# A change to a kernel

A Trainium2 kernel in raw Bass. Each change is traced through the code before it is run; then its result is given, and at the end why.

## The inputs

The reference program's inputs, by name, type and shape:

~~~text
x: float32 [6250, 256]
src: int32 [100000]
dst: int32 [100000]
L0_gnn_W_in: float32 [256, 256]
L0_gnn_b_in: float32 [256]
L0_gnn_W_agg: float32 [3, 256, 256]
L0_gnn_W_self: float32 [3, 256, 256]
L0_gnn_b_hid: float32 [3, 256]
L0_gnn_W_out: float32 [256, 256]
L0_gnn_b_out: float32 [256]
L0_ffn_router_w1: float32 [256, 128]
L0_ffn_router_b1: float32 [128]
L0_ffn_router_w2: float32 [128, 6]
L0_ffn_router_b2: float32 [6]
L0_ffn_expert_w1: float32 [6, 256, 256]
L0_ffn_expert_b1: float32 [6, 256]
L0_ffn_expert_w2: float32 [6, 256, 256]
L0_ffn_expert_b2: float32 [6, 256]
L0_ffn_expert_w3: float32 [6, 256, 256]
L0_ffn_expert_b3: float32 [6, 256]
~~~

## The kernel

This version passes the check below. Parts that the changes do not touch are left out, as marked.

~~~python
from contextlib import ExitStack
import concourse.bass as bass
from concourse import mybir
ACT = mybir.ActivationFunctionType
ALU = mybir.AluOpType
AX = mybir.AxisListType
F32 = mybir.dt.float32
F16 = mybir.dt.float16
I32 = mybir.dt.int32
P = 128
NODES = 6250
EDGES = 100000
C = 256
KC = C // P
LAYERS = 3
EXPERTS = 6
TOP_K = 2
EPS = 1e-5
NT = -(-NODES // P)
BODY = 7
BODIES = NT // BODY
PAIRS = [(0, 2), (2, 4), (4, 6), (6, 7)]
NPAIR = len(PAIRS)
COLS = 784
SLOTS = EDGES // P + NT + 3
RING = 17
STEPS = SLOTS // RING
HALF = 9
HALVES = [(0, HALF), (HALF, RING)]
AW = C + 1
PERM = 8
PW = SLOTS + 1
CUT = 512
SORT_STEPS = 28
PE_COLS = 448
SC_COLS = COLS - PE_COLS
SC_RING = SC_COLS // SORT_STEPS
SC_HALF = SC_RING // 2
# ... lines 39 to 44 stand in the diff
    return b % 2 if b < BODY - 1 else 2
T_BANK = [0, 1, 0, 1]
M_BANK = [2, 3, 4, 2]
G_BANK = [5, 6, 7, 5]
def t_freed(n, q):
    return n * NPAIR + (0 if q < 2 else q - 1)
def gnn_moe(nc, x, tgt, gat, w_in, b_in, w_agg, w_self, b_hid, w_out, b_out,
            r_w1, r_b1, r_w2, r_b2, e_w1, e_b1, e_w2, e_b2, e_w3, e_b3, out):
# ... lines 53 to 58 stand in the diff
        def sb(name, shape, dt=F32):
            return ctx.enter_context(nc.sbuf_tensor(name, shape, dt))
        def sem(name):
            return ctx.enter_context(nc.semaphore(name))
        banks = [ctx.enter_context(nc.psum_tensor(f"bank{k}", [P, CUT], F32)) for k in range(8)]
        acc = sb("acc", [P, NT * AW])
        selfp = sb("selfp", [P, NT * C])
        hT_all = sb("hT_all", [P, NT * C])
        gath = sb("gath", [P, RING * AW])
        onehot = sb("onehot", [P, RING * P])
        misc = sb("misc", [P, BODY * C])
        tables = sb("tables", [P, 2 * SLOTS])
        idx_ring = sb("idx_ring", [P, RING], I32)
        wg = sb("wg", [P, (LAYERS + 1) * KC * C])
        ws = sb("ws", [P, LAYERS * KC * C])
# ... lines 74 to 80 stand in the diff
        eps_t = sb("eps_t", [P, 1])
        rdeg = sb("rdeg", [P, NT])
        mv = sb("mv", [P, NT * 2])
        rstd = sb("rstd", [P, NT])
        nmr = sb("nmr", [P, NT])
        cnt = sb("cnt", [P, NT])
        base = sb("base", [P, NT])
        run_i = sb("run_i", [NT, 1], I32)
# ... lines 89 to 95 stand in the diff
        u_ring = gath[:, 0:BODY * C]
        g_ring = gath[:, BODY * C:2 * BODY * C]
        hT_ring = onehot[:, 0:BODY * C]
        u3 = u_ring.rearrange("p (t c) -> p t c", c=C)
# ... lines 100 to 135 left out
        dec_bi, dec_ci, scattered_recs = (v.bitcast(I32) for v in (dec_b, dec_c, dec_e))
        AFTER = 11 * COLS
        sc_slot, sc_rec, sc_temp, sc_pad = (
            selfp[:, AFTER + r * SC_COLS:AFTER + (r + 1) * SC_COLS].bitcast(I32) for r in range(4))
# ... lines 140 to 162 stand in the diff
        lg3, gt3, rk3, bt3 = (v.rearrange("p (t e) -> p t e", e=EXPERTS)
                              for v in (logits, gates, rank, beat))
        top3 = topv.unsqueeze(2)
        weights_in = sem("weights_in")
# ... lines 167 to 180 left out
        pos_added = sem("pos_added")
# ... lines 182 to 193 left out
        u_ready = sem("u_ready")
        t_done = sem("t_done")
        t_evac = sem("t_evac")
        m_done = sem("m_done")
        m_evac = sem("m_evac")
        g_done = sem("g_done")
        g_evac = sem("g_evac")
        g_stored = sem("g_stored")
        g_free = sem("g_free")
        h_kept = sem("h_kept")
# ... lines 204 to 206 left out
        gathered = [sem(f"gathered{b}") for b in range(RING)]
        ticks = {eng: sem(f"ticks_{name}")
# ... lines 209 to 216 left out
        ffn_weights = sem("ffn_weights")
        x_reloaded = sem("x_reloaded")
        y_loaded = sem("y_loaded")
        xy_used = sem("xy_used")
        x2_ready = sem("x2_ready")
        rh_done = sem("rh_done")
        rh_ready = sem("rh_ready")
        lg_done = sem("lg_done")
# ... lines 225 to 250 stand in the diff
            sp.dma_start(edge_s, gat.rearrange("(p c) -> p c", p=P)).then_inc(edges_in, 16)
            for i in range(BODIES):
                sp.dma_start(acc3[:, i * BODY:(i + 1) * BODY, 0:C],
# ... lines 254 to 262 left out
            sp.dma_start(wg4[:, LAYERS], w_out.rearrange("(k p) c -> p k c", p=P))\
                .then_inc(weights_in, 16)
            with nc.allow_non_contiguous_dma(reason="biases, one per partition"):
                sp.dma_start(bias_in[:, :], b_in.rearrange("(k p) -> p k", p=P))\
# ... lines 267 to 275 stand in the diff
                sp.wait_ge(g_stored, n * 16 + 16)
                sp.sem_inc(g_free, 1)
            sp.wait_ge(acc_zeroed, 1)
            by_slot = rec_dram[0:P * SLOTS, :].rearrange("(p c) a -> p (c a)", p=P)
            sp.dma_start(by_slot, acc[:, 0:SLOTS].bitcast(I32)).then_inc(table_cleared, 16)
# ... lines 281 to 286 left out
            with sp.Fori(0, LAYERS) as l:
                with sp.Fori(0, BODIES) as i:
                    store_g(i, l * BODIES + i + BODIES)
# ... lines 290 to 303 stand in the diff
            with sp.Fori(0, BODIES) as i:
                sp.wait_ge(xy_used, CREDIT + i)
# ... lines 306 to 314 stand in the diff
            pool.iota(iota_f[:, :], [[1, P]], base=0, channel_multiplier=0,
                      allow_small_or_imprecise_dtypes=True).then_inc(consts, 1)
            pool.iota(iota_h, [[1, PW]], base=0, channel_multiplier=0,
                      allow_small_or_imprecise_dtypes=True).then_inc(consts, 1)
            pool.memset(zeros[:, :], 0.0).then_inc(consts, 1)
            pool.memset(eps_t[:, :], EPS).then_inc(consts, 1)
            pool.memset(ones, 1.0).then_inc(consts, 1)
            pool.memset(ident[:, :], 0.0).then_inc(consts, 1)
            pool.wait_ge(consts, 6)
            pool.affine_select(out=ident[:, :], in_=ident[:, :], compare_op=ALU.not_equal, fill=1.0,
                               base=0, pattern=[[-1, P]], channel_multiplier=1).then_inc(consts, 1)
            pool.affine_select(out=lower, in_=ones, compare_op=ALU.is_gt, fill=0.0,
                               base=0, pattern=[[1, P]], channel_multiplier=-1).then_inc(consts, 1)
            pool.affine_select(out=lower_eq, in_=ones[:, 0:NT], compare_op=ALU.is_ge, fill=0.0,
                               base=0, pattern=[[1, NT]], channel_multiplier=-1).then_inc(consts, 1)
            def zero_sums(i, n):
                pool.wait_ge(u_ready, n * BODY + BODY)
                pool.tensor_copy(acc[:, bass.ds(i * (BODY * AW), BODY * AW)],
                                 zeros[:, 0:1].to_broadcast([P, BODY * AW])).then_inc(acc_zeroed, 1)
# ... lines 334 to 351 left out
            with pool.Fori(0, LAYERS) as l:
# ... lines 353 to 355 left out
                with pool.Fori(0, STEPS) as i:
                    n = l * STEPS + i
                    for b in range(RING):
# ... lines 359 to 362 left out
                        go(pool, summed, n * RING + (b + 1))
                        pool.indirect_dma_start(
                            gath3[:, b, 0:C], None, g_dram,
                            bass.IndirectOffsetOnAxis(ap=idx_ring[:, b:b + 1], axis=0))\
# ... lines 367 to 372 stand in the diff
            act.wait_ge(var_ready, 1)
            act.activation(rstd[:, :], mv3[:, :, 1], ACT.Sqrt, bias=eps_t[:, 0:1])\
                .then_inc(std_ready, 1)
            act.wait_ge(weights_in, 16 * (2 + 2 * LAYERS + 2))
            def evac_g(n):
                act.wait_ge(g_free, CREDIT + n)
                for q, (a, z) in enumerate(PAIRS):
                    act.wait_ge(g_done, NPAIR * n + (q + 1))
                    act.copy(g_ring[:, a * C:z * C], banks[G_BANK[q]][:, 0:(z - a) * C])\
                        .then_inc(g_evac, 1)
            def keep_h(i, n, ready):
                go(act, ready, CREDIT + NPAIR * n + NPAIR)
                act.copy(hT_all[:, bass.ds(i * (BODY * C), BODY * C)], hT_ring).then_inc(h_kept, 1)
# ... lines 386 to 388 left out
            with act.Fori(0, BODIES) as i:
                act.wait_ge(t_done, CREDIT + i * NPAIR)
                for b in range(BODY):
                    act.activation(u3[:, b], acc[:, bass.ds(i * (BODY * AW) + b * AW, C)],
                                   ACT.Identity, bias=nmr[:, bass.ds(i * BODY + b, 1)],
                                   scale=rstd[:, bass.ds(i * BODY + b, 1)]).then_inc(u_ready, 1)
# ... lines 395 to 407 left out
            def fill_half(h, step):
                ring = slice(h * SC_HALF, (h + 1) * SC_HALF)
                at = bass.ds(step * SC_RING + h * SC_HALF, SC_HALF)
# ... lines 411 to 420 left out
            with act.Fori(0, LAYERS) as l:
                act.wait_ge(h_kept, CREDIT + l * BODIES + BODIES)
                with act.Fori(0, STEPS) as i:
# ... lines 424 to 428 left out
                    act.copy(hT_self, hT_all[:, bass.ds(i * C, C)]).then_inc(selfT_ready, 1)
# ... lines 430 to 433 left out
                    act.copy(selfp[:, bass.ds(i * C, C)], banks[5][:, 0:C]).then_inc(self_evac, 1)
                with act.Fori(0, BODIES) as i:
                    n = l * BODIES + i + BODIES
                    act.wait_ge(h_kept, CREDIT + n)
                    for q, (a, z) in enumerate(PAIRS):
                        go(act, t_done, CREDIT + n * NPAIR + (q + 1))
                        for k in range(KC):
                            ins = act.activation(hr4[:, a:z, k],
                                                 by_tile(banks[T_BANK[q]], z - a)[:, :, k],
                                                 ACT.Relu, bias=bias_hid[:, bass.ds(l * KC + k, 1)])
                        ins.then_inc(t_evac, 1)
                    keep_h(i, n, t_evac)
                    evac_g(n)
            act.wait_ge(var_ready, 2)
# ... lines 448 to 458 stand in the diff
                for h in range(2):
                    act.wait_ge(rh_done, i * 2 + (h + 1))
                    act.activation(rhT[:, h * FH:(h + 1) * FH], banks[5 + h][:, 0:FH], ACT.Relu,
                                   bias=rb1).then_inc(rh_ready, 1)
# ... lines 463 to 481 stand in the diff
            pe.sem_inc(summed, RING)
            for semaphore in credited:
                pe.sem_inc(semaphore, CREDIT)
# ... lines 485 to 492 left out
            def transposes(n):
                for q, (a, z) in enumerate(PAIRS):
                    pe.wait_ge(u_ready, n * BODY + z)
                    pe.wait_ge(t_evac, CREDIT + t_freed(n, q))
                    for t in range(a, z):
                        for k in range(KC):
                            at = ((t - a) * KC + k) * P
                            ins = pe.transpose(banks[T_BANK[q]][:, at:at + P],
                                               u3[:, t, k * P:(k + 1) * P], ident[:, :])
                    ins.then_inc(t_done, 1)
# ... lines 503 to 517 left out
            with pe.Fori(0, BODIES) as i:
                transposes(i)
                for q, (a, z) in enumerate(PAIRS):
                    pe.wait_ge(t_evac, CREDIT + i * NPAIR + (q + 1))
                    pe.wait_ge(m_evac, CREDIT + i * NPAIR + (1 if q == 3 else 0))
                    for t in range(a, z):
                        for m in range(KC):
                            at = ((t - a) * KC + m) * P
# ... lines 526 to 536 left out
            with pe.Fori(0, PE_COLS // PERM) as i:
                for b in range(PERM):
                    pe.wait_ge(p_ready, i * PERM + (b + 2))
                    for part in range(2):
                        for k, (a, z) in enumerate(SPLIT):
                            ins = pe.matmul(banks[2 * part + k][:, 0:z - a], p_lo[:, b, part],
                                            p_hi[:, b, a:z], start=False, stop=False,
                                            skip_group_check=True)
# ... lines 545 to 578 left out
            pe.wait_ge(ffn_weights, 16 * FFN_LOADS)
            pe.wait_ge(g_evac, CREDIT + NPAIR * BODIES * (LAYERS + 1))
            with pe.Fori(0, BODIES) as i:
                n = i + (LAYERS + 1) * BODIES
                for q, (a, z) in enumerate(PAIRS):
                    pe.wait_ge(u_ready, n * BODY + z)
                    pe.wait_ge(t_evac, CREDIT + t_freed(n, q))
                    for t in range(a, z):
                        for k in range(KC):
                            at = (k * (z - a) + t - a) * P
                            ins = pe.transpose(banks[T_BANK[q]][:, at:at + P],
                                               f_ring[:, t, k * P:(k + 1) * P], ident[:, :])
                    ins.then_inc(t_done, 1)
                pe.wait_ge(t_evac, CREDIT + n * NPAIR + NPAIR)
                pe.wait_ge(rh_ready, CREDIT + i * 2)
# ... lines 594 to 600 stand in the diff
                pe.wait_ge(lg_evac, CREDIT + i)
                for t in range(BODY):
# ... lines 603 to 645 stand in the diff
            def link(ins):
                steps[0] += 1
                ins.then_inc(dve_step, 1)
                dve.wait_ge(dve_step, steps[0])
# ... lines 650 to 760 left out
            with dve.Fori(0, LAYERS) as l:
# ... lines 762 to 764 left out
                with dve.Fori(0, STEPS) as i:
                    n = l * STEPS + i
                    _, nodes = nc.values_load_multi_w_load_instructions(
                        slot_node[:, bass.ds(i * RING, RING)], engines=(mybir.EngineType.DVE,),
                        min_val=0, max_val=NT - 1,
                        skip_runtime_bounds_check_because="the table was cut to this range")
# ... lines 771 to 791 left out
                with dve.Fori(0, BODIES) as i:
                    n = l * BODIES + i + BODIES
                    dve.wait_ge(t_done, CREDIT + n * NPAIR)
                    for b in range(BODY):
                        nc.vector.scalar_tensor_tensor(
# ... lines 797 to 799 left out
                            ALU.mult, ALU.add).then_inc(u_ready, 1)
            dve.wait_ge(ffn_weights, 16 * FFN_LOADS)
            with dve.Fori(0, BODIES) as i:
                here = x2_all[:, bass.ds(i * BODY, BODY), :]
                dve.wait_ge(x_reloaded, i * 16 + 16)
                dve.wait_ge(y_loaded, i * 16 + 16)
                nc.vector.tensor_tensor(here, x_in, y_in, ALU.add).then_inc(xy_used, 1)
                dve.wait_ge(xy_used, CREDIT + i + 1)
# ... lines 808 to 810 left out
            dve.wait_ge(x2_ready, BODIES)
            row_stats(lambda t: x2_all[:, t])
            link(row_scales(2))
# ... lines 814 to 819 stand in the diff
                                            nmr[:, bass.ds(i * BODY + b, 1)],
                                            ALU.mult, ALU.add).then_inc(u_ready, 1)
                dve.wait_ge(lg_done, CREDIT + i + 1)
                nc.vector.tensor_tensor(lg3[:, bass.ds(i * BODY, BODY), :],
# ... lines 824 to 826 left out
                                        ALU.add).then_inc(lg_evac, 1)
            wide = top3.to_broadcast([P, NT, EXPERTS])
            dve.wait_ge(lg_evac, CREDIT + BODIES)
            link(nc.vector.tensor_reduce(topv, lg3, AX.X, ALU.max))
            nc.vector.tensor_tensor(gt3, lg3, wide, ALU.subtract).then_inc(soft_in, 1)
# ... lines 832 to 836 left out
            for o in range(EXPERTS):
# ... lines 838 to 843 left out
                if o < EXPERTS - 1:
                    r = EXPERTS - 1 - o
                    link(nc.vector.tensor_tensor(bt3[:, :, o + 1:],
                                                 gt3[:, :, o:o + 1].to_broadcast([P, NT, r]),
# ... lines 848 to 853 stand in the diff
            dve.wait_ge(soft_exp, 2)
            link(nc.vector.tensor_tensor(gates, gates, rank, ALU.mult))
# ... lines 856 to 882 stand in the diff
           L0_ffn_expert_b2, L0_ffn_expert_w3, L0_ffn_expert_b3):
    import numpy as np
    import concourse.bacc as bacc
# ... lines 886 to 912 left out
~~~

## The check

Each version is built for the chip and then run in the instruction-level simulator with its race detector on. The run must end, and the outputs must be finite and agree with the reference within bounds. A version can fail by a data race, a semaphore race, a deadlock, NaN or inf, wrong values, a read of memory that it has not written, or a refusal by the build. The simulator fills memory that was never written with NaN and refuses most reads of bytes that still belong to an earlier tile.

## Change 1, to the kernel above

~~~diff
--- before.py
+++ after.py
@@ -39,6 +39,15 @@
 assert PE_COLS % PERM == 0 and SC_COLS == SORT_STEPS * 2 * SC_HALF
 assert NT == BODIES * BODY == STEPS and SLOTS == STEPS * RING and COLS % PERM == 0
 FH = BODY * P // 2
+ITEMS = TOP_K * NT
+UNROLL = 8
+EHALF = UNROLL // 2
+ETILES = -(-(ITEMS + EXPERTS - 1) // UNROLL) * UNROLL
+ESTEPS = ETILES // UNROLL
+ROWS = TOP_K * NT * P
+EROW = 7
+WEXP = 3 * KC * C + 2 * KC + C
+WBUFS = 4
 def bank_of(b):
     return b % 4 if b < RING - 1 else 4
 def cum_of(b):
@@ -53,6 +62,10 @@
     g_dram = nc.dram_tensor("g_rows", [NT * P, C], F32, kind="Internal").ap()
     g_tiles = g_dram.rearrange("(t p) c -> p t c", p=P)
     rec_dram = nc.dram_tensor("records", [P * SLOTS + P * COLS, 1], I32, kind="Internal").ap()
+    f_dram = nc.dram_tensor("features", [NT * P, C], F32, kind="Internal").ap()
+    f_tiles = f_dram.rearrange("(t p) c -> p t c", p=P)
+    y_dram = nc.dram_tensor("expert_rows", [ROWS + ETILES * P, C], F32, kind="Internal").ap()
+    y_tiles = y_dram[0:ROWS, :].rearrange("(k t p) c -> p k t c", k=TOP_K, p=P)
     x_tiles = x.rearrange("(t p) c -> p t c", p=P)
     out_tiles = out.rearrange("(t p) c -> p t c", p=P)
     with ExitStack() as ctx:
@@ -74,7 +87,6 @@
         win = sb("win", [P, KC * C])
         bias_in = sb("bias_in", [P, KC])
         bias_hid = sb("bias_hid", [P, LAYERS * KC])
-        bias_e = sb("bias_e", [P, 2 * EXPERTS * KC])
         ident = sb("ident", [P, P])
         iota_f = sb("iota_f", [P, P])
         zeros = sb("zeros", [P, 1])
@@ -89,7 +101,6 @@
         run_j = sb("run_j", [NT, 1], I32)
         run_tiles = sb("run_tiles", [NT, 1])
         run_end = sb("run_end", [NT, 1])
-        w_body = sb("w_body", [P, BODY * EXPERTS])
         acc3 = acc[:, :].rearrange("p (t c) -> p t c", c=AW)
         gath3 = gath[:, :].rearrange("p (t c) -> p t c", c=AW)
         onehot3 = onehot[:, :].rearrange("p (t c) -> p t c", c=P)
@@ -140,23 +151,48 @@
         sc_ring = selfp[:, AFTER + 4 * SC_COLS:AFTER + 4 * SC_COLS + 2 * SC_RING].bitcast(I32)
         slot_ring, rec_ring = sc_ring[:, 0:SC_RING], sc_ring[:, SC_RING:2 * SC_RING]
         x2_all = selfp[:, :].rearrange("p (t c) -> p t c", c=C)
-        fT_all = hT_all[:, :].rearrange("p (k n) -> p k n", k=KC)
-        EW = KC * C
-        ew = acc[:, 0:EXPERTS * 3 * EW].rearrange("p (w e k c) -> p w e k c", w=3, e=EXPERTS, k=KC)
-        EXTRA = EXPERTS * 3 * EW
-        f_ring = acc[:, EXTRA:EXTRA + BODY * C].rearrange("p (t c) -> p t c", c=C)
-        rhT = acc[:, EXTRA + BODY * C:EXTRA + BODY * C + BODY * P]
-        h1T = gath[:, 0:BODY * C].rearrange("p (k n) -> p k n", k=KC)
-        h2T = gath[:, BODY * C:2 * BODY * C].rearrange("p (k n) -> p k n", k=KC)
+        experts = acc[:, 0:EXPERTS * WEXP]
+        ex3 = experts.rearrange("p (e c) -> p e c", e=EXPERTS)
+        f_ring = acc[:, EXPERTS * WEXP:EXPERTS * WEXP + BODY * C].rearrange("p (t c) -> p t c", c=C)
         x_in, y_in = u3, g3
-        be4 = bias_e[:, :].rearrange("p (w e k) -> p w e k", w=2, e=EXPERTS)
+        rhT = gath[:, 0:BODY * P]
+        f_in = [gath[:, b * C:(b + 1) * C] for b in range(UNROLL)]
+        y_out = [gath[:, (UNROLL + b) * C:(UNROLL + b + 1) * C] for b in range(UNROLL)]
+        taken = [0]
+        def room(words, parts=P):
+            a = taken[0]
+            taken[0] += words
+            assert taken[0] <= NT * C
+            return hT_all[0:parts, a:a + words]
+        fT_ring = hT_all[:, 0:BODY * C]
+        wbuf = [room(WEXP) for _ in range(WBUFS)]
+        fT, h1T, h2T = ([room(KC * P) for _ in range(2)] for _ in range(3))
+        item_lo = [room(P) for _ in range(EROW)]
+        item_hi = [room(ETILES) for _ in range(EROW)]
+        chosen, ranked = (room(EXPERTS * ITEMS) for _ in range(2))
+        ch3, ra3 = (v.rearrange("p (e j) -> p e j", e=EXPERTS) for v in (chosen, ranked))
+        item_no, eslot_lo, eslot_hi = (room(ITEMS) for _ in range(3))
+        eslot_i, etemp_i = (room(ITEMS).bitcast(I32) for _ in range(2))
+        gate = [room(NT) for _ in range(TOP_K)]
+        item_i, node_i, pad_i, etest_i = (room(ETILES).bitcast(I32) for _ in range(4))
+        pairs_in = hT_all[:, 0:4 * BODY * C].rearrange("p (b k t c) -> p b k t c", b=2, k=TOP_K, c=C)
         bout_t = onehot[:, 0:C]
         rw1 = onehot[:, C:C + KC * P].rearrange("p (k c) -> p k c", k=KC)
         rw2 = onehot[:, 2 * C:2 * C + EXPERTS]
         rb2 = onehot[:, 2 * C + EXPERTS:2 * C + 2 * EXPERTS]
         rb1 = onehot[:, 2 * C + 2 * EXPERTS:2 * C + 2 * EXPERTS + 1]
-        wT = onehot[0:EXPERTS, 3 * C:3 * C + BODY * P]
-        b3_t = onehot[0:EXPERTS, 3 * C + BODY * P:4 * C + BODY * P]
+        e_lower = onehot[:, 3 * C:3 * C + P]
+        e_ones = onehot[:, 3 * C + P:3 * C + 2 * P]
+        e_at = 3 * C + 2 * P
+        e_lower_eq, ecnt, ebase = (onehot[:, e_at + r * EXPERTS:e_at + (r + 1) * EXPERTS]
+                                   for r in range(3))
+        e_at += 3 * EXPERTS
+        node_ring, item_ring = (onehot[:, e_at + r * UNROLL:e_at + (r + 1) * UNROLL].bitcast(I32)
+                                for r in range(2))
+        e_at += 2 * UNROLL
+        e_past = onehot[0:EXPERTS, e_at:e_at + ETILES]
+        tile_expert = onehot[0:1, e_at + ETILES:e_at + 2 * ETILES].bitcast(I32)
+        e_wide = onehot[0:EXPERTS, e_at + 2 * ETILES:e_at + 2 * ETILES + P]
         NE = NT * EXPERTS
         logits, gates, rank, beat = (misc[:, r * NE:(r + 1) * NE] for r in range(4))
         topv = misc[:, 4 * NE:4 * NE + NT]
@@ -225,26 +261,46 @@
         lg_evac = sem("lg_evac")
         soft_in = sem("soft_in")
         soft_exp = sem("soft_exp")
-        w_ready = sem("w_ready")
-        wT_done = sem("wT_done")
-        wT_ready = sem("wT_ready")
-        h_done = sem("h_done")
-        h_evac = sem("h_evac")
+        f_stored = sem("f_stored")
+        f_free = sem("f_free")
+        e_consts = sem("e_consts")
+        ecnt_ready = sem("ecnt_ready")
+        experts_counted = sem("experts_counted")
+        e_sizes = sem("e_sizes")
+        ebase_sum = sem("ebase_sum")
+        item_ready = sem("item_ready")
+        item_used = sem("item_used")
+        tables_ready = sem("tables_ready")
+        rows_copied = sem("rows_copied")
+        items_copied = sem("items_copied")
+        fx_done = sem("fx_done")
+        fx_ready = sem("fx_ready")
+        words_ready = sem("words_ready")
+        h1_done = sem("h1_done")
+        h1_ready = sem("h1_ready")
+        h2_done = sem("h2_done")
+        h2_ready = sem("h2_ready")
         y_done = sem("y_done")
-        y_added = sem("y_added")
+        y_ready = sem("y_ready")
+        y_scattered = [sem(f"y_scattered{h}") for h in range(2)]
+        y_free = [sem(f"y_free{h}") for h in range(2)]
+        pairs_loaded = sem("pairs_loaded")
+        first_added = sem("first_added")
+        body_done = sem("body_done")
         out_stored = sem("out_stored")
         CREDIT = 1
-        credited = (pos_added, xy_used, t_done, t_evac, h_kept, g_free, self_done, lg_done, g_evac,
-                    m_evac, self_evac, rh_ready, lg_evac, h_evac, wT_done)
+        credited = (pos_added, f_free, y_free[0], y_free[1], xy_used, t_done, t_evac, h_kept, g_free, self_done, lg_done, g_evac,
+                    m_evac, self_evac, rh_ready, lg_evac, first_added, body_done)
         N_CONSTS = 9
-        FFN_EARLY = 3
-        FFN_LOADS = FFN_EARLY + 3 * EXPERTS + 5
+        FFN_LOADS = 5 * EXPERTS + 1 + 5
         SPLIT = ((0, CUT), (CUT, SLOTS))
-        WT_PARTS = ((0, 4), (4, BODY))
         block = ctx.enter_context(nc.Block())
         def go(eng, semaphore, value):
             eng.wait_ge(semaphore, value)
             eng.sem_inc(ticks[eng], 1)
+        def after(eng, semaphore, value):
+            if not isinstance(value, int) or value > 0:
+                eng.wait_ge(semaphore, value)
         @block.sync
         def _(sp):
             sp.dma_start(edge_t, tgt.rearrange("(p c) -> p c", p=P)).then_inc(edges_in, 16)
@@ -267,9 +323,6 @@
                     .then_inc(weights_in, 16)
                 sp.dma_start(bias_hid[:, :], b_hid.rearrange("l (k p) -> p (l k)", p=P))\
                     .then_inc(weights_in, 16)
-                for w, b in enumerate((e_b1, e_b2)):
-                    sp.dma_start(bias_e[:, w * EXPERTS * KC:(w + 1) * EXPERTS * KC],
-                                 b.rearrange("e (k p) -> p (e k)", p=P)).then_inc(ffn_weights, 16)
             def store_g(i, n):
                 sp.wait_ge(g_evac, CREDIT + NPAIR * n + NPAIR)
                 sp.dma_start(g_tiles[:, bass.ds(i * BODY, BODY), :], g3).then_inc(g_stored, 16)
@@ -290,14 +343,22 @@
             sp.wait_ge(acc_zeroed, BODIES * (LAYERS + 1))
             for w, src in enumerate((e_w1, e_w2, e_w3)):
                 for e in range(EXPERTS):
-                    sp.dma_start(ew[:, w, e], src[e].rearrange("(k p) c -> p k c", p=P))\
-                        .then_inc(ffn_weights, 16)
+                    sp.dma_start(ex3[:, e, w * KC * C:(w + 1) * KC * C]
+                                 .rearrange("p (k c) -> p k c", k=KC),
+                                 src[e].rearrange("(k p) c -> p k c", p=P)).then_inc(ffn_weights, 16)
+            with nc.allow_non_contiguous_dma(reason="biases, one per partition"):
+                for w, b in enumerate((e_b1, e_b2)):
+                    at = 3 * KC * C + w * KC
+                    for e in range(EXPERTS):
+                        sp.dma_start(ex3[:, e, at:at + KC], b[e].rearrange("(k p) -> p k", p=P))\
+                            .then_inc(ffn_weights, 16)
+            sp.dma_start(ex3[:, :, WEXP - C:WEXP], e_b3.unsqueeze(0).to_broadcast([P, EXPERTS, C]))\
+                .then_inc(ffn_weights, 16)
             sp.wait_ge(g_stored, 16 * BODIES * (LAYERS + 1))
             sp.wait_ge(h_kept, CREDIT + BODIES * (LAYERS + 1))
             sp.dma_start(rw1, r_w1.rearrange("(k p) c -> p k c", p=P)).then_inc(ffn_weights, 16)
             with nc.allow_non_contiguous_dma(reason="a bias, one per partition"):
                 sp.dma_start(rb1, r_b1.rearrange("(p a) -> p a", a=1)).then_inc(ffn_weights, 16)
-            sp.dma_start(b3_t, e_b3).then_inc(ffn_weights, 16)
             sp.dma_start(rw2, r_w2).then_inc(ffn_weights, 16)
             sp.dma_start(rb2, r_b2.unsqueeze(0).to_broadcast([P, EXPERTS])).then_inc(ffn_weights, 16)
             sp.dma_start(bout_t, b_out.unsqueeze(0).to_broadcast([P, C])).then_inc(ffn_weights, 16)
@@ -306,9 +367,30 @@
                 sp.dma_start(x_in, x_tiles[:, bass.ds(i * BODY, BODY), :]).then_inc(x_reloaded, 16)
                 sp.dma_start(y_in, g_tiles[:, bass.ds(i * BODY, BODY), :]).then_inc(y_loaded, 16)
             with sp.Fori(0, BODIES) as i:
-                sp.wait_ge(y_added, (i + 1) * (NPAIR * (EXPERTS + 1)) + NPAIR)
-                sp.dma_start(out_tiles[:, bass.ds(i * BODY, BODY), :],
-                             x2_all[:, bass.ds(i * BODY, BODY), :]).then_inc(out_stored, 16)
+                sp.wait_ge(u_ready, (i + (LAYERS + 1) * BODIES) * BODY + BODY)
+                sp.dma_start(f_tiles[:, bass.ds(i * BODY, BODY), :], f_ring).then_inc(f_stored, 16)
+                sp.wait_ge(f_stored, i * 16 + 16)
+                sp.sem_inc(f_free, 1)
+            with sp.Fori(0, ESTEPS) as i:
+                for h in range(2):
+                    sp.wait_ge(y_scattered[h], i * (16 * EHALF) + 16 * EHALF)
+                    sp.sem_inc(y_free[h], 1)
+            def load_pairs(i, b):
+                for k in range(TOP_K):
+                    sp.dma_start(pairs_in[:, b, k], y_tiles[:, k, i * BODY:(i + 1) * BODY, :])\
+                        .then_inc(pairs_loaded, 16)
+            sp.wait_ge(y_ready, ETILES)
+            for i in range(BODIES):
+                if i >= 2:
+                    sp.wait_ge(body_done, CREDIT + i - 1)
+                load_pairs(i, i % 2)
+                if i >= 1:
+                    sp.wait_ge(body_done, CREDIT + i)
+                    sp.dma_start(out_tiles[:, (i - 1) * BODY:i * BODY, :],
+                                 x2_all[:, (i - 1) * BODY:i * BODY, :]).then_inc(out_stored, 16)
+            sp.wait_ge(body_done, CREDIT + BODIES)
+            sp.dma_start(out_tiles[:, (BODIES - 1) * BODY:, :], x2_all[:, (BODIES - 1) * BODY:, :])\
+                .then_inc(out_stored, 16)
             sp.wait_ge(out_stored, 16 * BODIES)
         @block.gpsimd
         def _(pool):
@@ -367,6 +449,63 @@
                             .then_inc(gathered[b], 16)
                 with pool.Fori(0, BODIES) as i:
                     zero_sums(i, l * BODIES + i + BODIES)
+            pool.wait_ge(g_evac, CREDIT + NPAIR * BODIES * (LAYERS + 1))
+            pool.wait_ge(h_kept, CREDIT + BODIES * (LAYERS + 1))
+            pool.memset(e_ones, 1.0).then_inc(e_consts, 1)
+            pool.iota(item_no, [[P, ITEMS]], base=1, channel_multiplier=1,
+                      allow_small_or_imprecise_dtypes=True).then_inc(e_consts, 1)
+            pool.iota(pad_i, [[P, ETILES]], base=ROWS, channel_multiplier=1).then_inc(e_consts, 1)
+            pool.wait_ge(e_consts, 3)
+            pool.affine_select(out=e_lower, in_=e_ones, compare_op=ALU.is_gt, fill=0.0,
+                               base=0, pattern=[[1, P]], channel_multiplier=-1).then_inc(e_consts, 1)
+            pool.affine_select(out=e_lower_eq, in_=e_ones[:, 0:EXPERTS], compare_op=ALU.is_ge,
+                               fill=0.0, base=0, pattern=[[1, EXPERTS]],
+                               channel_multiplier=-1).then_inc(e_consts, 1)
+            def gather_tile(b):
+                pool.indirect_dma_start(
+                    f_in[b], None, f_dram,
+                    bass.IndirectOffsetOnAxis(ap=node_ring[:, b:b + 1], axis=0))\
+                    .then_inc(gathered[b], 16)
+            def copy_rows(i):
+                for b in range(UNROLL):
+                    go(pool, gathered[b], (i + LAYERS * STEPS) * 16)
+                pool.tensor_copy(node_ring, node_i[:, bass.ds(i * UNROLL, UNROLL)])\
+                    .then_inc(rows_copied, 1)
+                go(pool, rows_copied, i + 1)
+            def copy_items(i):
+                if not isinstance(i, int):
+                    for h in range(2):
+                        go(pool, y_scattered[h], i * (16 * EHALF))
+                pool.tensor_copy(item_ring, item_i[:, bass.ds(i * UNROLL, UNROLL)])\
+                    .then_inc(items_copied, 1)
+                go(pool, items_copied, i + 1)
+            def scatter_tile(i, b):
+                go(pool, y_ready, i * UNROLL + (b + 1))
+                pool.indirect_dma_start(
+                    y_dram, bass.IndirectOffsetOnAxis(ap=item_ring[:, b:b + 1], axis=0),
+                    y_out[b], None).then_inc(y_scattered[b // EHALF], 16)
+            def expert_step(i):
+                copy_rows(i + 1)
+                copy_items(i)
+                for b in range(UNROLL):
+                    go(pool, fx_done, i * UNROLL + (b + 1))
+                    gather_tile(b)
+                    scatter_tile(i, b)
+            pool.wait_ge(f_stored, 16 * BODIES)
+            pool.wait_ge(tables_ready, 1)
+            copy_rows(0)
+            for b in range(UNROLL):
+                gather_tile(b)
+            expert_step(0)
+            with pool.Fori(0, ESTEPS - 2) as i:
+                expert_step(i + 1)
+            pool.wait_ge(items_copied, ESTEPS - 1)
+            for h in range(2):
+                pool.wait_ge(y_scattered[h], (ESTEPS - 1) * (16 * EHALF))
+            pool.tensor_copy(item_ring, item_i[:, ETILES - UNROLL:]).then_inc(items_copied, 1)
+            pool.wait_ge(items_copied, ESTEPS)
+            for b in range(UNROLL):
+                scatter_tile(ESTEPS - 1, b)
         @block.scalar
         def _(act):
             act.wait_ge(consts, N_CONSTS)
@@ -448,11 +587,13 @@
             act.activation(rstd[:, :], mv3[:, :, 1], ACT.Sqrt, bias=eps_t[:, 0:1])\
                 .then_inc(std_ready, 1)
             act.wait_ge(ffn_weights, 16 * FFN_LOADS)
+            fT3 = fT_ring.rearrange("p (k n) -> p k n", k=KC)
             with act.Fori(0, BODIES) as i:
                 n = i + (LAYERS + 1) * BODIES
+                act.wait_ge(rh_ready, CREDIT + i * 2)
                 for q, (a, z) in enumerate(PAIRS):
                     act.wait_ge(t_done, CREDIT + n * NPAIR + (q + 1))
-                    act.copy(fT_all[:, :, bass.ds(i * (BODY * P) + a * P, (z - a) * P)],
+                    act.copy(fT3[:, :, a * P:z * P],
                              banks[T_BANK[q]][:, 0:(z - a) * C].rearrange("p (k n) -> p k n", k=KC))\
                         .then_inc(t_evac, 1)
                 act.wait_ge(lg_done, CREDIT + i)
@@ -463,19 +604,33 @@
             for k in range(2):
                 act.wait_ge(soft_in, k + 1)
                 act.activation(gates, gates, ACT.Exp).then_inc(soft_exp, 1)
-            with act.Fori(0, BODIES) as i:
-                for h, (a, z) in enumerate(WT_PARTS):
-                    act.wait_ge(wT_done, CREDIT + i * 2 + (h + 1))
-                    act.copy(wT[:, a * P:z * P], banks[h][0:EXPERTS, 0:(z - a) * P])\
-                        .then_inc(wT_ready, 1)
-                for e in range(EXPERTS):
-                    for w, dst in enumerate((h1T, h2T)):
-                        for k in range(4):
-                            h, m = k // 2, k % 2
-                            act.wait_ge(h_done, i * (EXPERTS * 8) + (8 * e + 4 * w + k + 1))
-                            act.activation(dst[:, m, h * FH:(h + 1) * FH], banks[k][:, 0:FH],
-                                           ACT.Relu, bias=be4[:, w, e, m:m + 1])\
-                                .then_inc(h_evac, 1)
+            def features_out(n, b):
+                after(act, fx_done, n + 1)
+                after(act, h1_done, n - 1)
+                act.copy(fT[b % 2], banks[b % 2][:, 0:C]).then_inc(fx_ready, 1)
+            def hidden_out(n, b, w, dst, done, ready, used):
+                after(act, done, n + 1)
+                after(act, used, n - 1)
+                for m in range(KC):
+                    at = 3 * KC * C + w * KC + m
+                    ins = act.activation(dst[b % 2][:, m * P:(m + 1) * P],
+                                         banks[2 + 2 * w + b % 2][:, m * P:(m + 1) * P], ACT.Relu,
+                                         bias=wbuf[b % WBUFS][:, at:at + 1])
+                ins.then_inc(ready, 1)
+            def act_slot(n, b, first=0, last=WBUFS):
+                if first <= 0 < last:
+                    features_out(n, b)
+                if first <= 1 < last:
+                    hidden_out(n - 1, b - 1, 0, h1T, h1_done, h1_ready, h2_done)
+                if first <= 2 < last:
+                    hidden_out(n - 2, b - 2, 1, h2T, h2_done, h2_ready, y_done)
+            for b in range(UNROLL):
+                act_slot(b, b, last=b + 1)
+            with act.Fori(0, ESTEPS - 1) as i:
+                for b in range(UNROLL):
+                    act_slot((i + 1) * UNROLL + b, b)
+            for b in range(2):
+                act_slot(ETILES + b, b, first=b + 1)
         @block.tensor
         def _(pe):
             pe.wait_ge(consts, N_CONSTS)
@@ -594,7 +749,7 @@
                 for h in range(2):
                     for k in range(KC):
                         ins = pe.matmul(banks[5 + h][:, 0:FH], rw1[:, k],
-                                        fT_all[:, k, bass.ds(i * (BODY * P) + h * FH, FH)],
+                                        fT_ring[:, k * 2 * FH + h * FH:k * 2 * FH + (h + 1) * FH],
                                         start=(k == 0), stop=(k == KC - 1))
                     ins.then_inc(rh_done, 1)
                 pe.wait_ge(rh_ready, CREDIT + i * 2 + 2)
@@ -603,43 +758,73 @@
                     ins = pe.matmul(banks[7][:, t * EXPERTS:(t + 1) * EXPERTS],
                                     rhT[:, t * P:(t + 1) * P], rw2, start=True, stop=True)
                 ins.then_inc(lg_done, 1)
-            pe.sem_inc(y_added, NPAIR)
-            with pe.Fori(0, BODIES) as i:
-                pe.wait_ge(w_ready, i + 1)
-                pe.wait_ge(h_evac, CREDIT + i * (EXPERTS * 8))
-                for h, (a, z) in enumerate(WT_PARTS):
-                    for t in range(a, z):
-                        ins = pe.transpose(banks[h][0:EXPERTS, (t - a) * P:(t - a + 1) * P],
-                                           w_body[:, t * EXPERTS:(t + 1) * EXPERTS], ident[:, :])
-                    ins.then_inc(wT_done, 1)
-                pe.wait_ge(wT_ready, i * 2 + 2)
-                for q, (a, z) in enumerate(PAIRS):
-                    pe.wait_ge(y_added, i * (NPAIR * (EXPERTS + 1)) + (q + 1))
-                    for t in range(a, z):
-                        ins = pe.matmul(banks[4 + q][:, (t - a) * C:(t - a + 1) * C],
-                                        wT[:, t * P:(t + 1) * P], b3_t, start=True, stop=True)
-                    ins.then_inc(y_done, 1)
-                for e in range(EXPERTS):
-                    for w in range(2):
-                        for k in range(4):
-                            h, m = k // 2, k % 2
-                            pe.wait_ge(h_evac, CREDIT + i * (EXPERTS * 8) + (8 * e + (2 * h + 2) * w))
-                            for kk in range(KC):
-                                rhs = (fT_all[:, kk, bass.ds(i * (BODY * P) + h * FH, FH)]
-                                       if w == 0 else h1T[:, kk, h * FH:(h + 1) * FH])
-                                ins = pe.matmul(banks[k][:, 0:FH],
-                                                ew[:, w, e, kk, m * P:(m + 1) * P], rhs,
-                                                start=(kk == 0), stop=(kk == KC - 1))
-                            ins.then_inc(h_done, 1)
-                    for q, (a, z) in enumerate(PAIRS):
-                        pe.wait_ge(h_evac, CREDIT + i * (EXPERTS * 8) + (8 * e + (6 if z * P <= FH else 8)))
-                        pe.wait_ge(y_added, i * (NPAIR * (EXPERTS + 1)) + ((e + 1) * NPAIR + q + 1))
-                        for t in range(a, z):
-                            for kk in range(KC):
-                                ins = pe.matmul(banks[4 + q][:, (t - a) * C:(t - a + 1) * C],
-                                                h2T[:, kk, t * P:(t + 1) * P], ew[:, 2, e, kk],
-                                                start=(kk == 0), stop=(kk == KC - 1))
-                        ins.then_inc(y_done, 1)
+            pe.wait_ge(e_consts, 5)
+            pe.wait_ge(ecnt_ready, 1)
+            pe.matmul(banks[0][0:EXPERTS, 0:1], ecnt, e_ones[:, 0:1], start=True, stop=True)\
+                .then_inc(experts_counted, 1)
+            pe.wait_ge(e_sizes, 1)
+            pe.matmul(banks[1][:, 0:EXPERTS], e_wide, e_lower[0:EXPERTS, 0:EXPERTS],
+                      start=True, stop=False)
+            pe.matmul(banks[1][:, 0:EXPERTS], e_lower, ecnt, start=False, stop=True)
+            pe.matmul(banks[2][0:EXPERTS, 0:1], e_lower_eq[0:EXPERTS, 0:EXPERTS],
+                      run_tiles[0:EXPERTS, :], start=True, stop=True).then_inc(ebase_sum, 1)
+            pe.matmul(banks[3][:, 0:ETILES], ident[:, :], zeros[:, :].to_broadcast([P, ETILES]),
+                      start=True, stop=False, skip_group_check=True)
+            pe.sem_inc(item_used, EROW)
+            with pe.Fori(0, ITEMS // EROW) as i:
+                for b in range(EROW):
+                    pe.wait_ge(item_ready, i * EROW + (b + 1))
+                    pe.matmul(banks[3][:, 0:ETILES], item_lo[b], item_hi[b], start=False, stop=False,
+                              skip_group_check=True).then_inc(item_used, 1)
+            pe.matmul(banks[3][:, 0:ETILES], ident[:, :], zeros[:, :].to_broadcast([P, ETILES]),
+                      start=False, stop=True, skip_group_check=True)
+            pe.matmul(banks[4][:, 0:ETILES], e_ones[0:EXPERTS, :], e_past, start=True, stop=True)\
+                .then_inc(item_used, 1)
+            def turn(n, b, step):
+                pe.wait_ge(gathered[b], (step + LAYERS * STEPS + 1) * 16)
+                after(pe, fx_ready, n - 1)
+                for k in range(KC):
+                    ins = pe.transpose(banks[b % 2][:, k * P:(k + 1) * P],
+                                       f_in[b][:, k * P:(k + 1) * P], ident[:, :])
+                ins.then_inc(fx_done, 1)
+            def hidden(n, b, w, src, src_ready, done, bank_read):
+                after(pe, src_ready, n + 1)
+                if w == 0:
+                    after(pe, words_ready, n + 1)
+                after(pe, bank_read, n - 1)
+                for m in range(KC):
+                    for k in range(KC):
+                        at = w * KC * C + k * C + m * P
+                        ins = pe.matmul(banks[2 + 2 * w + b % 2][:, m * P:(m + 1) * P],
+                                        wbuf[b % WBUFS][:, at:at + P],
+                                        src[b % 2][:, k * P:(k + 1) * P],
+                                        start=(k == 0), stop=(k == KC - 1))
+                ins.then_inc(done, 1)
+            def rows_out(n, b):
+                after(pe, h2_ready, n + 1)
+                after(pe, y_ready, n - 1)
+                for k in range(KC):
+                    at = 2 * KC * C + k * C
+                    ins = pe.matmul(banks[6 + b % 2][:, 0:C], h2T[b % 2][:, k * P:(k + 1) * P],
+                                    wbuf[b % WBUFS][:, at:at + C], start=(k == 0), stop=(k == KC - 1))
+                ins.then_inc(y_done, 1)
+            def pe_slot(n, b, step, first=0, last=WBUFS):
+                if first <= 0 < last:
+                    turn(n, b, step)
+                if first <= 1 < last:
+                    hidden(n - 1, b - 1, 0, fT, fx_ready, h1_done, h1_ready)
+                if first <= 2 < last:
+                    hidden(n - 2, b - 2, 1, h1T, h1_ready, h2_done, h2_ready)
+                if first <= 3 < last:
+                    rows_out(n - 3, b - 3)
+            pe.wait_ge(tables_ready, 1)
+            for b in range(UNROLL):
+                pe_slot(b, b, 0, last=b + 1)
+            with pe.Fori(0, ESTEPS - 1) as i:
+                for b in range(UNROLL):
+                    pe_slot((i + 1) * UNROLL + b, b, i + 1)
+            for b in range(3):
+                pe_slot(ETILES + b, b, 0, first=b + 1)
         @block.vector
         def _(dve):
             steps = [0]
@@ -814,6 +999,7 @@
             with dve.Fori(0, BODIES) as i:
                 n = i + (LAYERS + 1) * BODIES
                 dve.wait_ge(t_done, CREDIT + n * NPAIR)
+                go(dve, f_free, CREDIT + i)
                 for b in range(BODY):
                     nc.vector.tensor_scalar(f_ring[:, b], selfp[:, bass.ds(i * (BODY * C) + b * C, C)],
                                             rstd[:, bass.ds(i * BODY + b, 1)],
@@ -848,6 +1034,11 @@
                                                  gt3[:, :, o + 1:], ALU.is_ge))
                     link(nc.vector.tensor_tensor(rk3[:, :, o + 1:], rk3[:, :, o + 1:],
                                                  bt3[:, :, o + 1:], ALU.add))
+            by_expert = rk3.rearrange("p t e -> p e t")
+            for k in range(TOP_K):
+                link(nc.vector.tensor_scalar(ch3[:, :, k * NT:(k + 1) * NT], by_expert, float(k), None,
+                                             ALU.is_equal))
+            nc.vector.tensor_reduce(ecnt, ch3, AX.X, ALU.add).then_inc(ecnt_ready, 1)
             link(nc.vector.tensor_scalar(rank, rank, float(TOP_K), None, ALU.is_lt))
             link(nc.vector.tensor_reduce(topv, gt3, AX.X, ALU.max))
             nc.vector.tensor_tensor(gt3, gt3, wide, ALU.subtract).then_inc(soft_in, 1)
@@ -856,27 +1047,94 @@
             link(nc.vector.tensor_reduce(topv, gt3, AX.X, ALU.add))
             link(nc.vector.reciprocal(topv, topv))
             link(nc.vector.tensor_tensor(gt3, gt3, wide, ALU.mult))
-            with dve.Fori(0, BODIES) as i:
-                dve.wait_ge(wT_done, CREDIT + i * 2)
-                nc.vector.tensor_copy(w_body[:, :], gates[:, bass.ds(i * (BODY * EXPERTS),
-                                                                     BODY * EXPERTS)])\
-                    .then_inc(w_ready, 1)
-                for e in range(EXPERTS + 1):
-                    for q, (a, z) in enumerate(PAIRS):
-                        done = i * (NPAIR * (EXPERTS + 1)) + (e * NPAIR + q + 1)
-                        dve.wait_ge(y_done, done)
-                        dve.wait_ge(y_added, done)
-                        for t in range(a, z):
-                            here = selfp[:, bass.ds(i * (BODY * C) + t * C, C)]
-                            part = banks[4 + q][:, (t - a) * C:(t - a + 1) * C]
-                            if e == 0:
-                                ins = nc.vector.tensor_tensor(here, here, part, ALU.add)
-                            else:
-                                gate = gates[:, bass.ds(i * (BODY * EXPERTS)
-                                                        + (t * EXPERTS + e - 1), 1)]
-                                ins = nc.vector.scalar_tensor_tensor(here, part, gate, here,
-                                                                     ALU.mult, ALU.add)
-                        ins.then_inc(y_added, 1)
+            for k in range(TOP_K):
+                picked = ch3[:, :, k * NT:(k + 1) * NT].rearrange("p e t -> p t e")
+                link(nc.vector.tensor_tensor(bt3, gt3, picked, ALU.mult))
+                link(nc.vector.tensor_reduce(gate[k], bt3, AX.X, ALU.add))
+            dve.wait_ge(experts_counted, 1)
+            link(nc.vector.tensor_scalar(run_i[0:EXPERTS, :], banks[0][0:EXPERTS, 0:1], float(P - 1),
+                                         None, ALU.add))
+            link(nc.vector.tensor_scalar(run_j[0:EXPERTS, :], run_i[0:EXPERTS, :], 7, None,
+                                         ALU.arith_shift_right))
+            link(nc.vector.tensor_copy(run_tiles[0:EXPERTS, :], run_j[0:EXPERTS, :]))
+            nc.vector.tensor_scalar(e_wide, e_ones[0:EXPERTS, :], run_tiles[0:EXPERTS, 0:1], float(P),
+                                    ALU.mult, ALU.mult).then_inc(e_sizes, 1)
+            dve.wait_ge(ebase_sum, 1)
+            link(nc.vector.tensor_copy(ebase, banks[1][:, 0:EXPERTS]))
+            link(nc.vector.tensor_copy(run_end[0:EXPERTS, :], banks[2][0:EXPERTS, 0:1]))
+            for e in range(EXPERTS):
+                ins = nc.vector.tensor_tensor_scan(ra3[:, e], ch3[:, e], ch3[:, e], ebase[:, e:e + 1],
+                                                   ALU.add, ALU.bypass)
+            link(ins)
+            link(nc.vector.tensor_tensor(ranked, ranked, chosen, ALU.mult))
+            link(nc.vector.tensor_reduce(eslot_lo, ra3.rearrange("p e j -> p j e"), AX.X, ALU.add))
+            link(nc.vector.tensor_scalar(eslot_i, eslot_lo, -1.0, None, ALU.add))
+            link(nc.vector.tensor_scalar(etemp_i, eslot_i, 7, None, ALU.arith_shift_right))
+            link(nc.vector.tensor_copy(eslot_hi, etemp_i))
+            link(nc.vector.tensor_scalar(etemp_i, eslot_i, P - 1, None, ALU.bitwise_and))
+            link(nc.vector.tensor_copy(eslot_lo, etemp_i))
+            link(nc.vector.tensor_scalar(e_past, iota_f[0:EXPERTS, 0:ETILES],
+                                         run_end[0:EXPERTS, 0:1], None, ALU.is_ge))
+            with dve.Fori(0, ITEMS // EROW) as i:
+                for b in range(EROW):
+                    dve.wait_ge(item_used, i * EROW + (b + 1))
+                    at = bass.ds(i * EROW + b, 1)
+                    nc.vector.tensor_scalar(item_lo[b], iota_f[:, :], eslot_lo[:, at],
+                                            item_no[:, at], ALU.is_equal, ALU.mult)
+                    nc.vector.tensor_scalar(item_hi[b], iota_f[:, 0:ETILES], eslot_hi[:, at], None,
+                                            ALU.is_equal).then_inc(item_ready, 1)
+            dve.wait_ge(item_used, ITEMS + EROW + 1)
+            link(nc.vector.tensor_scalar(item_i, banks[3][:, 0:ETILES], -1.0, None, ALU.add))
+            link(nc.vector.tensor_scalar(etest_i, item_i, float(NT * P), float(-NT * P),
+                                         ALU.is_ge, ALU.mult))
+            link(nc.vector.tensor_tensor(node_i, item_i, etest_i, ALU.add))
+            link(nc.vector.tensor_scalar(node_i, node_i, 0.0, None, ALU.max))
+            link(nc.vector.tensor_scalar(etest_i, item_i, 0.0, None, ALU.is_lt))
+            link(nc.vector.tensor_scalar(pad_i, pad_i, 1.0, None, ALU.add))
+            link(nc.vector.tensor_tensor(pad_i, pad_i, etest_i, ALU.mult))
+            link(nc.vector.tensor_tensor(item_i, item_i, pad_i, ALU.add))
+            link(nc.vector.tensor_scalar(tile_expert, banks[4][0:1, 0:ETILES], float(EXPERTS - 1),
+                                         None, ALU.min))
+            dve.sem_inc(tables_ready, 1)
+            def words_in(n, b, expert):
+                after(dve, y_done, n - 3)
+                after(dve, y_ready, n - 3)
+                nc.vector.tensor_copy(wbuf[b % WBUFS], experts[:, bass.ds(expert * WEXP, WEXP)])\
+                    .then_inc(words_ready, 1)
+            def rows_in(n, b, step):
+                after(dve, y_done, n + 1)
+                dve.wait_ge(y_free[b // EHALF], CREDIT + step)
+                nc.vector.tensor_tensor(y_out[b], banks[6 + b % 2][:, 0:C],
+                                        wbuf[b % WBUFS][:, WEXP - C:WEXP], ALU.add)\
+                    .then_inc(y_ready, 1)
+            def load_experts(step):
+                _, which = nc.values_load_multi_w_load_instructions(
+                    tile_expert[:, bass.ds(step * UNROLL, UNROLL)],
+                    engines=(mybir.EngineType.DVE,), min_val=0, max_val=EXPERTS - 1,
+                    skip_runtime_bounds_check_because="the table was cut to this range")
+                return which
+            which = load_experts(0)
+            for b in range(UNROLL):
+                words_in(b, b, which[b])
+                if b >= 3:
+                    rows_in(b - 3, b - 3, 0)
+            with dve.Fori(0, ESTEPS - 1) as i:
+                which = load_experts(i + 1)
+                for b in range(UNROLL):
+                    words_in((i + 1) * UNROLL + b, b, which[b])
+                    rows_in((i + 1) * UNROLL + b - 3, (b - 3) % UNROLL, i + 1 if b >= 3 else i)
+            for b in range(3):
+                rows_in(ETILES + b - 3, UNROLL + b - 3, ESTEPS - 1)
+            for i in range(BODIES):
+                dve.wait_ge(pairs_loaded, 16 * TOP_K * (i + 1))
+                for k in range(TOP_K):
+                    for t in range(i * BODY, (i + 1) * BODY):
+                        ins = nc.vector.scalar_tensor_tensor(
+                            x2_all[:, t], pairs_in[:, i % 2, k, t - i * BODY], gate[k][:, t:t + 1],
+                            x2_all[:, t], ALU.mult, ALU.add)
+                    ins.then_inc(first_added if k == 0 else body_done, 1)
+                    if k == 0:
+                        dve.wait_ge(first_added, CREDIT + i + 1)
 def kernel(x, src, dst, L0_gnn_W_in, L0_gnn_b_in, L0_gnn_W_agg, L0_gnn_W_self, L0_gnn_b_hid,
            L0_gnn_W_out, L0_gnn_b_out, L0_ffn_router_w1, L0_ffn_router_b1, L0_ffn_router_w2,
            L0_ffn_router_b2, L0_ffn_expert_w1, L0_ffn_expert_b1, L0_ffn_expert_w2,
~~~

### Trace

1. Hunks in order.
- Constants: ITEMS=98, ETILES=104, ESTEPS=13, ROWS=12544, WEXP=1796.
- DRAM: `f_dram`, `y_dram` added; SBUF: `bias_e`, `w_body` removed.
- Views: experts and `f_ring` in `acc`; `rhT`, `f_in`, `y_out` in `gath`; `wbuf`, tables and `pairs_in` in `hT_all`; small tables in `onehot`.
- Semaphores: new set, `credited` extended, FFN_LOADS=36, `after` added.
- SP: expert loads, `f_ring` stores, `y_free`, pair loads, output stores.
- Pool: constants, gathers, scatters.
- ACT: `fT_ring`, then a pipeline on banks 0–5.
- PE: count, tables, pipeline on banks 0–7.
- DVE: `f_free`, tables, `words_in`, `rows_in`, final sum.

2. Do the views fit? `acc` holds 49*257 = 12593 words; 6*1796 + 1792 = 12568. `gath` holds 4369; 16*256 = 4096. `room` ends at 7184 + 1536 + 896 + 728 + 1176 + 294 + 196 + 98 + 416 = 12524, under 12544. `onehot` reaches 1394 of 2176. `pairs_in` takes 7168 words, all inside the 7184 of `wbuf`.

3. Do the loads reach `16 * FFN_LOADS`? 18 matrices, 12 biases, one `e_b3`, and five router and output loads make 36. Every printed wait asks for the total, so partial counts cannot mislead it.

4. Is `f_ring` rewritten under a reader? DVE waits `t_done`, and `go(dve, f_free, CREDIT + i)`; SP raises `f_free` only after `f_stored` reaches i*16+16. Trip 0 passes on the credit, trip 6 needs six stores. `fT_ring`: ACT waits `rh_ready` at CREDIT + 2i, which follows its `rh_done` waits, so the router matmuls have read it. The members of `ticks` are on lines left out.

5. Are the dispatch tables right? `ebase` is 128 times the tiles of lower experts plus earlier partitions' counts; the scan adds the inclusive position, and -1 gives the slot. An item is k*6272 + t*128 + p, matching `y_tiles`' "(k t p)". At most 103 tiles are used. A pad becomes -1 + (ROWS + 128t + p) + 1, whose maximum is 12544 + 13311, the last row of `y_dram`. `item_used` ends at 7 + 98 + 1 = 106, which DVE awaits. Bank 3 is reused by PE only after `tables_ready`, so its read has finished.

6. Gather and scatter loops. `copy_rows(0)` waits 147*16 on each slot. Step 0 copies set 1's rows, then gathers tile b after `fx_done` b+1; `expert_step` runs for 0, 1..11, so sets 1..12 are gathered. Could pool hang on `y_ready` 8i+6? That tile needs turn 8i+8, whose gather was issued at b=0 of the same step. `item_ring` is rewritten only after both `y_scattered` halves reach i*64, all four scatters of each half. Set i+1 cannot add to a half early, since `rows_in` needs `y_free`. These waits name complete sets.

7. Pipeline. For tile n, `words_in` waits `y_done` n-3 and `y_ready` n-3, so tile n-4 has left `wbuf[b % 4]`. `hidden` waits its source at n+1 and its bank's evacuation at n-1; `features_out` waits `h1_done` n-1. At b=0, index b-1 selects `wbuf[3]`, correct since 8 is a multiple of 4. ACT's tail finishes tiles 102 and 103, PE's the last three. `rows_in` in the tail takes step 12 with buffers 5, 6, 7. Banks 0/1, 2/3, 4/5 and 6/7 alternate under those waits.

8. Can pairs overwrite live weights or read unwritten rows? SP first passes `y_scattered` at 13*64 for both halves, then `sp.wait_ge(y_ready, ETILES)`. The last `y_ready` follows all `y_done`, hence all reads of `wbuf`; all scatters have landed.

9. Does `pairs_loaded` identify a body? `load_pairs` issues two DMAs, each `.then_inc(pairs_loaded, 16)`. SP at i=0 has no wait: 32 increments are pending. At i=1 the `if i >= 2` guard is skipped, and `load_pairs(1, 1)` issues two more before SP waits on `body_done`. Four DMAs now share one semaphore, with 64 pending.

10. DVE's first test is `dve.wait_ge(pairs_loaded, 16 * TOP_K * (i + 1))`, thus 32. The Trainium skill states in its DMA page that a DMA's 16 increments come from engines finishing independently, that completion is not FIFO per issuing engine, and that two DMAs in flight on one semaphore let a wait pass before the earlier one has fully landed. Here 30 increments from body 0 plus two from body 1 reach 32 while part of `pairs_in[:, 0]` is missing.

11. Does another line hold body 1 back? The buffer parity separates the addresses, not the counts. `body_done` at CREDIT + 1 is awaited only after `load_pairs(1, 1)`. At i=2, SP waits `body_done` 2, then issues body 2 while body 1 may still be in flight; DVE's wait for 64 is open to the same mixture. Nothing closes it; the older `x_reloaded` is gated by `xy_used` between loads, which this sequence lacks.

12. Remainder. The k=1 additions wait `first_added` at CREDIT+i+1, outputs wait `body_done`, and buffer reuse at i waits for body i-2. Those orders hold.

13. Weighing: sizes, tables, pipeline and bank turns close. The one open place is `pairs_loaded`: the wait for 32 can be met by different increments on the very first body. A semaphore race there is the forecast, with the unordered read of `pairs_in` as its consequence; a simulator that lands one queue's DMAs in order would be the way to a pass.

Verdict before the run: it fails with a semaphore race (chance of passing: 21 in 100).

### Result

The version failed with a semaphore race.

~~~text
SemaphoreRace: DVE (I-4358) waits for semaphore $205 pairs_loaded >= 32, which can be met by SP (I-240) (incremented it to 16), SP (I-241) (incremented it to 32) and also by SP (I-242) (incremented it to 48), SP (I-243) (incremented it to 64): on hardware the wait may pass after either.
~~~

## Trying a fix

Steps 9 to 11 found it: I-240 and I-241 are body 0's loads, I-242 and I-243 body 1's, all counted on `pairs_loaded` before DVE's wait for 32 in I-4358. A repair needs one count per half of `pairs_in`, which keeps both bodies in flight.

~~~diff
--- before.py
+++ after.py
@@ -285,5 +285,5 @@
         y_scattered = [sem(f"y_scattered{h}") for h in range(2)]
         y_free = [sem(f"y_free{h}") for h in range(2)]
-        pairs_loaded = sem("pairs_loaded")
+        pairs_loaded = [sem(f"pairs_loaded{b}") for b in range(2)]
         first_added = sem("first_added")
         body_done = sem("body_done")
@@ -379,5 +379,5 @@
                 for k in range(TOP_K):
                     sp.dma_start(pairs_in[:, b, k], y_tiles[:, k, i * BODY:(i + 1) * BODY, :])\
-                        .then_inc(pairs_loaded, 16)
+                        .then_inc(pairs_loaded[b], 16)
             sp.wait_ge(y_ready, ETILES)
             for i in range(BODIES):
@@ -1127,5 +1127,5 @@
                 rows_in(ETILES + b - 3, UNROLL + b - 3, ESTEPS - 1)
             for i in range(BODIES):
-                dve.wait_ge(pairs_loaded, 16 * TOP_K * (i + 1))
+                dve.wait_ge(pairs_loaded[i % 2], 16 * TOP_K * (i // 2 + 1))
                 for k in range(TOP_K):
                     for t in range(i * BODY, (i + 1) * BODY):
~~~

Each half's semaphore gains 32 per body, and DVE waits for 32, 64, 96 and at most 128. Body i + 2 is loaded only after `body_done` of body i, hence after DVE's wait for body i, so no later increment can stand in. `out_stored` is awaited only at its total. The new risks are one more semaphore and a fault in the output stores that the stop hid; both look small. Chance of passing: 90 in 100.

The patched version passed the check.

The run confirms the two semaphores for the halves of `pairs_in`; the patched version was not run on a chip. The patch cures the fault: each wait names the full count of its own half. It adds no wait and gives up no overlap, at the price of one more semaphore. The output stores brought no second fault. `out_stored` needs no mending, since it is awaited only at `16 * BODIES`.

## Why change 1 failed

The rule that decides the case is in the Trainium skill's DMA page: a DMA's 16 increments come from engines that finish independently, so a wait for part of what is in flight on one semaphore can pass on another transfer's increments. An increment that the wait does not count is safe when it is ordered after the wait or after the increments that the wait counts, and body 1's were ordered after neither. The two loads of one body may share a semaphore, since DVE waits for both. A chip would be harmed too: DVE could read stale parts of `pairs_in[:, 0]` (not run). Before the change these loads did not exist: expert outputs were added from PSUM under `y_done` and `y_added`.

The trace in hindsight. The forecast was right, by the real cause. Steps 9 and 10 decided it, and step 11 rightly found no line holding body 1 back. Recounted sums agree: 12568, 12524, 1394, 36 loads, 106, 13*64. Step 4 noted that `ticks` stands on left-out lines, and nothing rested on it. Step 13's doubt, a simulator that lands one queue's DMAs in order, is settled: the checker objects to the mixed increments. The trace named no second fault, and the patched version showed none.

To carry over. When double-buffered loads are added, count how many DMAs can be in flight on one semaphore at each wait: if the next buffer's load can add to it before the consumer's wait has passed and before the counted loads have landed, give each buffer its own semaphore, or order that load after the wait or after the counted increments.
